# A change to a kernel

A Trainium2 kernel in Tile. Each change is traced through the code before it is run; then its result is given, and at the end why.

## The inputs

From the reference program:

~~~python
kernel_name = 'mk_decoder_postln_d1_seqx_r8_1e11f3'
~~~

The reference program's inputs, by name, type and shape:

~~~text
x: float32 [32, 64, 256]
ctx_512: float32 [32, 64, 64]
L0_attn_memory: float32 [256, 128]
L0_attn_Wq: float32 [1024, 256]
L0_attn_Wk: float32 [1024, 128]
L0_attn_Wv: float32 [1024, 128]
L0_attn_Wo: float32 [256, 1024]
L0_attn_log_beta: float32 [8]
L0_attn_g_state: float32 [256]
L0_attn_b_state: float32 [256]
L0_attn_g_mem: float32 [128]
L0_attn_b_mem: float32 [128]
L0_xattn_Wq: float32 [2048, 256]
L0_xattn_w_kc_q: float32 [16, 128, 192]
L0_xattn_w_kc_kv: float32 [16, 128, 64]
L0_xattn_W_qr: float32 [16, 192, 64]
L0_xattn_W_kr: float32 [16, 64, 64]
L0_xattn_Wo: float32 [256, 2048]
L0_ffn_weight: float32 [256, 256]
L0_ffn_scale_weight: float32 [256]
L0_ffn_bias: float32 [256]
~~~

## The kernel

This version passes the check below.

~~~python
from contextlib import ExitStack
import numpy as np
import concourse.bass as bass
import concourse.tile as tile
from concourse import mybir
from concourse.masks import make_identity
from concourse._compat import with_exitstack
F32 = mybir.dt.float32
AF = mybir.ActivationFunctionType
ALU = mybir.AluOpType
AX = mybir.AxisListType
PSUM = bass.MemoryType.PSUM
P = 128
NT = 2048
D = 256
NPAIR = NT // (2 * P)
H = 8
N = 256
MD = 128
STEPS = 3
NEWTON = 10
XG = 8
DC = 64
EPS = 1e-5
TOP = 8
GUESS = (-0.472, 2.806)
NS = D + H
SLACK = 1e-3
STREAMS = 4
TILES = 64
LAT = 0.15
WEIGH = 0.05
TAIL = 1.5
TAILS = 2
class Do:
    def __init__(self, *ops, take="", give="", lag=0.0):
        self.ops, self.take, self.give, self.lag = ops, take, give, lag
class Fork:
    def __init__(self, parts):
        self.parts = list(parts)
class Wait:
    def __init__(self, *events):
        self.events = events
class Tell:
    def __init__(self, event):
        self.event = event
class Rank:
    def __init__(self, rank):
        self.rank = rank
class Task:
    def __init__(self, gen, rank, ready, parent=None):
        self.gen, self.rank, self.ready, self.parent = gen, rank, ready, parent
        self.todo, self.children = None, 0
def arrange(parts, slots):
    free = dict.fromkeys(("pe", "act", "dve", "pool", "dma"), 0.0)
    slots = {k: [0.0] * n for k, n in slots.items()}
    told = {}
    tasks = []
    def advance(task, value=None):
        while True:
            try:
                step = task.gen.send(value)
            except StopIteration:
                tasks.remove(task)
                up = task.parent
                if up:
                    up.children -= 1
                    up.ready = max(up.ready, task.ready)
                    if not up.children:
                        advance(up)
                return
            value = None
            if isinstance(step, Tell):
                told[step.event] = task.ready
            elif isinstance(step, Rank):
                task.rank = step.rank
            elif isinstance(step, Fork):
                task.todo = None
                task.children = len(step.parts)
                for p in step.parts:
                    add(p, task.rank, task.ready, task)
                return
            else:
                task.todo = step
                return
    def add(gen, rank, ready, parent=None):
        task = Task(gen, rank, ready, parent)
        tasks.append(task)
        advance(task)
    for gen, rank, ready in parts:
        add(gen, rank, ready)
    while tasks:
        best = None
        for n, task in enumerate(tasks):
            do = task.todo
            if task.children or do is None:
                continue
            if isinstance(do, Wait):
                if all(e in told for e in do.events):
                    best = (-1.0, 0, n, task, None)
                    break
                continue
            start = task.ready
            for k in set(do.take):
                need = do.take.count(k)
                if len(slots[k]) < need:
                    start = None
                    break
                start = max(start, sorted(slots[k])[need - 1])
            if start is None:
                continue
            engines = []
            for op in do.ops:
                engines.append(min(op, key=lambda e: (max(start, free[e]) + op[e], op[e])))
            at = max([start] + [free[e] for e in engines[:1]])
            key = (at + WEIGH * task.rank, task.rank, n, task, engines)
            if best is None or key[:3] < best[:3]:
                best = key
        assert best, "no part can go on"
        _, _, _, task, engines = best
        do = task.todo
        if isinstance(do, Wait):
            task.ready = max([task.ready] + [told[e] for e in do.events])
            advance(task)
            continue
        start = task.ready
        for k in do.take:
            slots[k].sort()
            start = max(start, slots[k].pop(0))
        end = start
        for op, e in zip(do.ops, engines):
            free[e] = max(start, free[e]) + op[e]
            end = max(end, free[e])
        for k in do.give:
            slots[k].append(end)
        task.ready = end + LAT + do.lag
        advance(task, engines[0])
@with_exitstack
def decoder_kernel(ctx: ExitStack, tc: tile.TileContext, t: dict, out: bass.AP):
    nc = tc.nc
    engine = {"dve": nc.vector, "act": nc.scalar, "pool": nc.gpsimd}
    const = ctx.enter_context(tc.tile_pool(name="const", bufs=1))
    banks = ctx.enter_context(tc.tile_pool(name="banks", bufs=8, space=PSUM))
    small = ctx.enter_context(tc.tile_pool(name="small", bufs=4))
    tiles = ctx.enter_context(tc.tile_pool(name="tiles", bufs=TILES))
    nc.scalar.add_instruction(
        mybir.InstLoadActFuncSet(
            name=nc.get_next_instruction_name(), engine=mybir.EngineType.Activation, ins=[], outs=[], act_func_set_id=6
        )
    )
    ident = const.tile([P, P], F32, name="ident")
    make_identity(nc, ident)
    eps = const.tile([P, 1], F32, name="eps")
    nc.gpsimd.memset(eps, EPS)
    one = const.tile([P, 1], F32, name="one")
    nc.gpsimd.memset(one, 1.0)
    first = const.tile([P, 2 * H, TOP], F32, name="first")
    nc.gpsimd.memset(first, 1.0)
    nc.gpsimd.memset(first[:, :, 0:1], 0.0)
    inv_k = const.tile([P, 1, TOP], F32, name="inv_k")
    rsq_k = const.tile([P, 1, TOP], F32, name="rsq_k")
    for k in range(TOP):
        nc.gpsimd.memset(inv_k[:, :, k : k + 1], 1.0 / (k + 1))
        nc.gpsimd.memset(rsq_k[:, :, k : k + 1], float(1.0 / np.sqrt(k + 1)))
    WK = const.tile([P, 2, H, N], F32, name="WK")
    VK = const.tile([P, 2, H, N], F32, name="VK")
    VO = const.tile([P, 2, H, NS], F32, name="VO")
    B = const.tile([P, 2, XG * P], F32, name="B")
    C = const.tile([P, XG, D], F32, name="C")
    fw = const.tile([P, 2, D], F32, name="fw")
    fb = const.tile([P, D], F32, name="fb")
    gb = const.tile([P, 2, 2], F32, name="gb")
    gbm = const.tile([P, 2], F32, name="gbm")
    hb = const.tile([P, H], F32, name="hb")
    mnT = const.tile([P, N], F32, name="mnT")
    kvr = const.tile([P, NT // P, DC], F32, name="kvr")
    sums = const.tile([P, NPAIR, STEPS, 2, H], F32, name="sums")
    def new(shape, name):
        return tiles.tile(shape, F32, tag="u", name=name)
    def bank(shape, name):
        return banks.tile(shape, F32, tag="b", name=name)
    def copy(e, dst, src):
        if e == "act":
            nc.scalar.copy(dst, src)
        else:
            nc.vector.tensor_copy(dst, src)
    def moved(n):
        return {"act": 0.05 + 0.00084 * n, "dve": 0.065 + 0.00105 * n}
    def ln(dst, x2, w=D):
        st = small.tile([P, 2, 6], F32, tag="ln_st", name="ln_st")
        mv = small.tile([P, 2, 2], F32, tag="ln_mv", name="ln_mv")
        rs = small.tile([P, 2], F32, tag="ln_rs", name="ln_rs")
        tt = small.tile([P, 2], F32, tag="ln_tt", name="ln_tt")
        yield Do({"dve": 0.9})
        for j in range(2):
            nc.vector.bn_stats(st[:, j, :], x2[:, j, :])
            nc.vector.bn_aggr(mv[:, j, :], st[:, j, :])
        yield Do({"act": 0.25})
        nc.scalar.activation(rs, mv[:, :, 1], AF.Ln, bias=eps)
        nc.scalar.activation(rs, rs, AF.Exp, scale=-0.5)
        yield Do({"dve": 0.5})
        nc.vector.scalar_tensor_tensor(tt, mv[:, :, 1], EPS, rs, ALU.add, ALU.mult)
        nc.vector.scalar_tensor_tensor(tt, tt, -0.5, rs, ALU.mult, ALU.mult)
        nc.vector.scalar_tensor_tensor(rs, tt, 1.5, rs, ALU.add, ALU.mult)
        nc.vector.scalar_tensor_tensor(tt, mv[:, :, 0], -1.0, rs, ALU.mult, ALU.mult)
        e = yield Do({"pool": 0.8, "dve": 0.65})
        for j in range(2):
            engine[e].tensor_scalar(dst[:, j, :], x2[:, j, :], rs[:, j : j + 1], tt[:, j : j + 1], ALU.mult, ALU.add)
    def prepare_memory():
        yield Do({"dma": 1.0}, take="uu")
        mem = new([P, 2, MD], "mem")
        nc.sync.dma_start(mem, t["memory"].rearrange("(c p) d -> p c d", p=P))
        nc.scalar.dma_start(gbm[:, 0:1], t["g_mem"].rearrange("(p o) -> p o", o=1))
        nc.scalar.dma_start(gbm[:, 1:2], t["b_mem"].rearrange("(p o) -> p o", o=1))
        nc.scalar.dma_start(hb, t["log_beta"].partition_broadcast(P))
        yield Do({"dma": 3.0})
        mz = new([P, 2, MD], "mz")
        yield from ln(mz, mem)
        yield Do({"act": 0.2}, {"dve": 0.1})
        nc.scalar.activation(hb, hb, AF.Exp)
        nc.vector.tensor_scalar_mul(hb, hb, 0.5)
        yield Do({"pe": 0.4}, take="b")
        pt = bank([P, 4, P], "pt_mem")
        for c in range(2):
            nc.tensor.transpose(pt[:, c, :], mz[:, c, :], ident)
        yield Do({"act": 0.45}, give="buu")
        nc.scalar.activation(
            mnT, pt[:, 0:2, :].rearrange("p c n -> p (c n)"), AF.Identity, bias=gbm[:, 1:2], scale=gbm[:, 0:1]
        )
        yield Tell("mnT")
    def prepare_head(h):
        yield Do({"dma": 1.5}, take="uu")
        wqv = new([P, D + MD], f"wqv{h}")
        wko = new([P, MD + D], f"wko{h}")
        rows = slice(h * P, (h + 1) * P)
        nc.sync.dma_start(wko[:, 0:MD], t["Wk"][rows, :])
        nc.sync.dma_start(wqv[:, 0:D], t["Wq"][rows, :])
        nc.sync.dma_start(wqv[:, D : D + MD], t["Wv"][rows, :])
        nc.scalar.dma_start(wko[:, MD : MD + D], t["WoT"][rows, :])
        wo = wko[:, MD : MD + D]
        if h == 0:
            for c in range(2):
                nc.scalar.dma_start(gb[:, c, 0:1], t["g_state"][c * P : (c + 1) * P].rearrange("(p o) -> p o", o=1))
                nc.scalar.dma_start(gb[:, c, 1:2], t["b_state"][c * P : (c + 1) * P].rearrange("(p o) -> p o", o=1))
        yield Do({"pe": 0.65}, take="b")
        pg = bank([P, D + MD], f"pg{h}")
        nc.tensor.matmul(pg, wko[:, 0:MD], wqv, start=True, stop=True)
        e = yield Do(moved(D + MD), take="u", give="b")
        gp = new([P, D + MD], f"gp{h}")
        copy(e, gp, pg)
        yield Wait("mnT")
        yield Do({"pe": 0.86}, take="b")
        pk = bank([P, 2, N], f"pk{h}")
        for c in range(2):
            nc.tensor.matmul(pk[:, c, :], gp[:, c * P : (c + 1) * P], mnT, start=True, stop=True)
        e = yield Do({"act": 0.57, "dve": 0.66}, give="b")
        if e == "act":
            nc.scalar.activation(WK[:, :, h, :], pk, AF.Copy, scale=hb[:, h : h + 1])
        else:
            nc.vector.tensor_scalar_mul(WK[:, :, h, :], pk, hb[:, h : h + 1])
        yield Tell(("WK", h))
        yield Rank(0.5)
        yield Do({"pe": 0.86}, take="b")
        pr = bank([P, N + D], f"pr{h}")
        nc.tensor.matmul(pr[:, 0:N], gp[:, D : D + MD], mnT, start=True, stop=True)
        nc.tensor.matmul(pr[:, N : N + D], wqv[:, D : D + MD], wo, start=True, stop=True)
        yield Do({"act": 0.62}, take="u", give="buu")
        ru = new([P, N + D], f"ru{h}")
        nc.scalar.activation(ru[:, 0:N], pr[:, 0:N], AF.Copy, scale=hb[:, h : h + 1])
        nc.scalar.copy(ru[:, N : N + D], pr[:, N : N + D])
        for c in range(2):
            yield Do({"pe": 0.86}, take="b")
            pv = bank([P, N + D], f"pv{h}_{c}")
            nc.tensor.matmul(pv, mnT[:, c * P : (c + 1) * P], ru, start=True, stop=True)
            yield Do({"dve": 0.5}, {"act": 0.4}, give="b")
            last = small.tile([P, 1], F32, tag="last", name="last")
            nc.vector.tensor_scalar(last, pv[:, N - 1 : N], -1.0, 1.0, ALU.mult, ALU.add)
            nc.vector.tensor_scalar(VK[:, c, h, :], pv[:, 0:N], last, None, ALU.add)
            nc.scalar.copy(VO[:, c, h, 0:D], pv[:, N : N + D])
        yield Do({"pool": 0.1}, give="uu")
        nc.gpsimd.memset(VO[:, :, h, D:NS], 0.0)
        nc.gpsimd.memset(VO[:, :, h, D + h : D + h + 1], 1.0)
        yield Tell(("VK", h))
    def prepare_rest():
        yield Do({"dma": 1.0}, {"pool": 1.0}, take="u")
        fs = new([P, D], "fs")
        nc.gpsimd.dma_start(fw, t["fwT"].rearrange("(c p) o -> p c o", p=P))
        nc.gpsimd.dma_start(fs, t["fscale"].partition_broadcast(P))
        nc.gpsimd.dma_start(fb, t["fbias"].partition_broadcast(P))
        yield Do({"dma": 1.0}, {"pool": 1.0}, take="uuu")
        kv = [new([P, NT // P // 2, DC], f"kv{a}") for a in range(2)]
        cs = new([P, 2, DC], "cs")
        nc.gpsimd.dma_start(cs, t["rope"])
        for a in range(2):
            nc.gpsimd.dma_start(kv[a], t["kv"].rearrange("(a i p) d -> a p i d", a=2, p=P)[a])
        for c in range(2):
            yield Do({"pool": 0.7})
            nc.gpsimd.tensor_mul(fw[:, c, :], fw[:, c, :], fs)
        half = DC // 2
        wide = [P, NT // P // 2, half]
        for k in range(2):
            at = kvr[:, k * 8 : k * 8 + 8, :]
            yield Do({"pool": 2.0}, take="u")
            rot = new([P, NT // P // 2, DC], f"rot{k}")
            for a, b in ((0, half), (half, 0)):
                nc.gpsimd.tensor_mul(
                    rot[:, :, a : a + half],
                    kv[k][:, :, b : b + half],
                    cs[:, 1:2, a : a + half].to_broadcast(wide),
                )
            yield Do({"pool": 2.5}, give="uu")
            nc.gpsimd.tensor_mul(at, kv[k], cs[:, 0:1, :].to_broadcast([P, NT // P // 2, DC]))
            nc.gpsimd.tensor_add(at, at, rot)
        yield Do({"pool": 0.1}, give="uu")
        yield Tell("kv")
    def prepare_cross():
        for g in range(XG):
            yield Do({"dma": 3.0}, take="uuuuu")
            wq = new([P, 2, D], f"xwq{g}")
            wc = new([96, 2, 2, P], f"xwc{g}")
            wrk = new([64, 2, 192 + DC], f"xwr{g}")
            wo = new([P, 2, D], f"xwo{g}")
            mix = new([P, 8, DC], f"xmix{g}")
            wkv, e_sb, f_sb = mix[:, 0:2, :], mix[0:96, 2:6, :], mix[:, 6:8, :]
            wr, wkr = wrk[:, :, 0:192], wrk[:, :, 192:]
            rows = slice(g * 2 * P, (g + 1) * 2 * P)
            nc.sync.dma_start(wr, t["W_qrT"][g])
            nc.sync.dma_start(wkr, t["W_krT"][g])
            nc.sync.dma_start(wc, t["w_kc_qT"][g])
            nc.sync.dma_start(wq, t["xWq"][rows, :].rearrange("(h k) i -> k h i", k=P))
            nc.sync.dma_start(wkv, t["w_kc_kv"][2 * g : 2 * g + 2].rearrange("h k d -> k h d"))
            nc.sync.dma_start(wo, t["xWoT"][rows, :].rearrange("(h k) o -> k h o", k=P))
            yield Do({"pe": 0.45}, take="b")
            pe = bank([P, 512], f"pe{g}")
            for h in range(2):
                for c in range(2):
                    at = (2 * h + c) * DC
                    nc.tensor.matmul(
                        pe[0:96, at : at + DC], wr[:, h, c * 96 : (c + 1) * 96], wkr[:, h, :], start=True, stop=True
                    )
            e = yield Do(moved(4 * DC), give="b")
            copy(e, e_sb, pe[0:96, 0 : 4 * DC].rearrange("p (a d) -> p a d", d=DC))
            yield Do({"pe": 0.45}, take="b")
            pf = bank([P, 512], f"pf{g}")
            for h in range(2):
                for c in range(2):
                    nc.tensor.matmul(
                        pf[:, h * DC : (h + 1) * DC], wc[:, h, c, :], e_sb[:, 2 * h + c, :], start=(c == 0), stop=(c == 1)
                    )
            e = yield Do(moved(2 * DC), give="b")
            copy(e, f_sb, pf[:, 0 : 2 * DC].rearrange("p (a d) -> p a d", d=DC))
            yield Do({"pe": 0.45}, take="b")
            pb = bank([P, 512], f"pb{g}")
            for c in range(2):
                for h in range(2):
                    at = (2 * c + h) * DC
                    nc.tensor.matmul(
                        pb[:, at : at + DC], wq[:, h, c * P : (c + 1) * P], f_sb[:, h, :], start=True, stop=True
                    )
            e = yield Do(moved(2 * P), give="b")
            copy(e, B[:, :, g * P : (g + 1) * P], pb[:, 0 : 2 * P].rearrange("p (c d) -> p c d", d=P))
            yield Do({"pe": 0.6}, take="b")
            pc = bank([P, 512], f"pc{g}")
            for h in range(2):
                nc.tensor.matmul(pc[h * DC : (h + 1) * DC, 0:D], wkv[:, h, :], wo[:, h, :], start=True, stop=True)
            e = yield Do(moved(D), give="buuuuu")
            copy(e, C[:, g, :], pc[:, 0:D])
        yield Tell("cross")
    ROWS = 2 * H
    HP = H // 2
    class Rows:
        def __init__(self):
            self.tile = new([P, 4 * N // 2], "rows")
            self.top = self.tile[:, 0 : ROWS * TOP].rearrange("p (r k) -> p r k", k=TOP)
            self.at = ROWS * TOP
        def __call__(self, *shape):
            n = int(np.prod(shape)) if shape else ROWS
            assert self.at + n <= 2 * N
            a = self.tile[:, self.at : self.at + n]
            self.at += n
            return a.rearrange("p (a b) -> p a b", b=shape[1]) if shape else a
    def pairs(a):
        return a.rearrange("p (a k) -> p a k", k=2)
    def scores(s, rows, j, hp, operands):
        yield Do({"pe": 1.74}, take="b")
        ps = bank([P, 2, N], "ps")
        for k in range(2):
            left, right = operands(k)
            for c in range(2):
                nc.tensor.matmul(ps[:, k, :], left[:, c, :], right[:, c, :], start=(c == 0), stop=(c == 1))
        yield Do({"act": 0.48}, take="u", give="b")
        s[j][hp] = new([P, 2, N], "s")
        nc.scalar.copy(s[j][hp], ps)
        yield Do({"dve": 0.67})
        for k in range(2):
            nc.vector.max(rows.top[:, j * H + 2 * hp + k, :], s[j][hp][:, k, :])
    def guess(row):
        wide = [P, ROWS, TOP]
        top, x1 = row.top, row.top[:, :, 0:1]
        flat = lambda a: a.rearrange("p r k -> p (r k)")
        yield Do({"dve": 0.2}, take="u")
        work = new([P, 4, ROWS, TOP], "work")
        y, y2, m, q = (work[:, i] for i in range(4))
        nc.vector.tensor_tensor(y, top, x1.to_broadcast(wide), ALU.subtract)
        yield Do({"dve": 0.2}, {"pool": 0.36})
        nc.gpsimd.tensor_mul(y2, y, y)
        nc.vector.tensor_tensor_scan(flat(m), flat(first), flat(y), 0.0, ALU.mult, ALU.add)
        yield Do({"dve": 0.2}, {"pool": 0.36})
        nc.vector.tensor_tensor_scan(flat(q), flat(first), flat(y2), 0.0, ALU.mult, ALU.add)
        c1 = y2
        nc.gpsimd.tensor_tensor(c1, m, inv_k.to_broadcast(wide), ALU.mult)
        yield Do({"dve": 0.55}, lag=0.3)
        nc.vector.tensor_mul(m, m, c1)
        nc.vector.tensor_sub(m, m, q)
        nc.vector.tensor_scalar(m, m, 1.0, 1e-12, ALU.add, ALU.max)
        yield Do({"act": 0.35}, lag=0.2)
        nc.scalar.activation(m, m, AF.Ln)
        nc.scalar.activation(m, m, AF.Exp, scale=0.5)
        yield Do({"dve": 0.85}, lag=0.4)
        nc.vector.tensor_tensor(m, m, rsq_k.to_broadcast(wide), ALU.mult)
        nc.vector.tensor_sub(m, c1, m)
        nc.vector.tensor_tensor(m, m, y, ALU.min)
        tau = row(ROWS, 1)
        nc.vector.tensor_reduce(tau, m, AX.X, ALU.max)
        yield Do({"dve": 0.42}, give="u", lag=0.4)
        d = row()
        nc.vector.tensor_sub(d, y[:, :, TOP - 1], tau[:, :, 0])
        e = row()
        nc.vector.tensor_scalar(e, d, GUESS[1], GUESS[0], ALU.mult, ALU.add)
        nc.vector.scalar_tensor_tensor(e, e, 0.0, d, ALU.max, ALU.mult)
        a = row()
        nc.vector.scalar_tensor_tensor(a, tau[:, :, 0], -1.0, e, ALU.mult, ALU.subtract)
        return a
    def evaluate(s, bias, st):
        def part(j, hp):
            yield Do({"act": 0.8}, take="u")
            r = new([P, N, 2], "r")
            for k in range(2):
                at = j * H + 2 * hp + k
                nc.scalar.activation(r[:, :, k], s[j][hp][:, k, :], AF.Relu, bias=bias[:, at : at + 1])
            yield Do({"dve": 0.6}, give="u")
            nc.vector.bn_stats(st[:, j * HP + hp, :], r.rearrange("p n k -> p (n k)"))
        yield Fork(part(j, hp) for j in range(2) for hp in range(HP))
    def norm(st, row):
        mean, m2 = st[:, :, 1:5:3], st[:, :, 2:6:3]
        f = row(HP * 2, 2)
        nc.vector.scalar_tensor_tensor(f, mean, float(N), mean, ALU.mult, ALU.mult)
        nc.vector.tensor_add(f, f, m2)
        return mean, f
    def slope(st, a, row):
        yield Do({"dve": 0.4}, lag=0.4)
        mean, f = norm(st, row)
        g = row()
        nc.vector.tensor_mul(pairs(g), mean, pairs(a))
        nc.vector.reciprocal(g, g)
        yield Do({"act": 0.12}, {"dve": 0.1}, lag=0.1)
        lf = row()
        nc.scalar.activation(pairs(lf), f, AF.Ln)
        nc.vector.tensor_mul(pairs(g), f, pairs(g))
        yield Do({"dve": 0.1}, lag=0.1)
        e = row()
        nc.vector.scalar_tensor_tensor(e, lf, -1.0 / (2 * N), g, ALU.mult, ALU.mult)
        return g, e
    def threshold(s, row):
        x1 = row.top[:, :, 0]
        a = yield from guess(row)
        b = row()
        nc.vector.tensor_sub(b, a, x1)
        st = row(HP * 2, 6)
        yield from evaluate(s, b, st)
        g0, e0 = yield from slope(st, a, row)
        yield Do({"act": 0.12}, {"dve": 0.3})
        ex = row()
        nc.scalar.activation(ex, e0, AF.Exp)
        w = row()
        nc.vector.scalar_tensor_tensor(w, e0, 1e-20, g0, ALU.add, ALU.mult)
        nc.vector.reciprocal(w, w)
        yield Do({"dve": 0.2}, lag=0.2)
        a1 = row()
        nc.vector.tensor_mul(a1, a, ex)
        b = row()
        nc.vector.tensor_sub(b, a1, x1)
        yield from evaluate(s, b, st)
        g1, e1 = yield from slope(st, a1, row)
        yield Do({"dve": 0.8}, lag=0.8)
        c = row()
        nc.vector.tensor_sub(c, g0, g1)
        nc.vector.tensor_mul(c, c, w)
        nc.vector.scalar_tensor_tensor(c, c, 0.5, e1, ALU.mult, ALU.mult)
        nc.vector.tensor_scalar(c, c, 0.5, -0.5, ALU.min, ALU.max)
        nc.vector.scalar_tensor_tensor(c, c, 1.0, e1, ALU.subtract, ALU.mult)
        h = row()
        nc.vector.scalar_tensor_tensor(h, c, 0.5, c, ALU.mult, ALU.mult)
        nc.vector.tensor_sub(h, h, c)
        nc.vector.scalar_tensor_tensor(h, h, 1.0, a1, ALU.add, ALU.mult)
        b = row()
        nc.vector.tensor_sub(b, h, x1)
        return b
    def threshold_long(s, row):
        x1 = row.top[:, :, 0]
        yield Do({"dve": 0.1})
        b = row()
        nc.vector.tensor_scalar(b, x1, -1.0, 1.0, ALU.mult, ALU.add)
        at = row.at
        for it in range(NEWTON):
            row.at = at
            st = row(HP * 2, 6)
            yield from evaluate(s, b, st)
            yield Do({"dve": 1.0})
            mean, f = norm(st, row)
            d = row()
            rm = row()
            nc.vector.reciprocal(pairs(rm), mean)
            if it == NEWTON - 1:
                nc.vector.tensor_scalar(pairs(d), f, 1.0, 0.5, ALU.subtract, ALU.mult)
            else:
                nc.scalar.activation(pairs(d), f, AF.Ln)
                nc.scalar.activation(d, d, AF.Exp, scale=0.5)
                nc.vector.tensor_sub(pairs(d), f, pairs(d))
            nc.vector.scalar_tensor_tensor(d, d, -1.0 / N, rm, ALU.mult, ALU.mult)
            nc.vector.tensor_add(b, b, d)
        return b
    def transpose_pair(x2, name):
        pt = bank([P, 4, P], name)
        for c in range(2):
            for j in range(2):
                nc.tensor.transpose(pt[:, 2 * c + j, :], x2[:, j, c * P : (c + 1) * P], ident)
        return pt.rearrange("p (c j) n -> p c (j n)", c=2)
    xv = t["x"].rearrange("(q j p) d -> q p j d", j=2, p=P)
    ov = out.rearrange("(q j p) d -> q p j d", j=2, p=P)
    def step_part(q, step, s, b, rows, j, hp, y, acc):
        old = s[j][hp]
        at = j * H + 2 * hp
        e = yield Do({"dve": 0.53, "act": 0.8})
        for k in range(2):
            if e == "act":
                nc.scalar.activation(old[:, k, :], old[:, k, :], AF.Relu, bias=b[:, at + k : at + k + 1])
            else:
                nc.vector.tensor_scalar(old[:, k, :], old[:, k, :], b[:, at + k : at + k + 1], 0.0, ALU.add, ALU.max)
        yield Do({"pe": 0.44}, take="b", give="u")
        pt = bank([P, 4, P], "pt_w")
        for k in range(2):
            for c in range(2):
                nc.tensor.transpose(pt[:, 2 * k + c, :], old[:, k, c * P : (c + 1) * P], ident)
        yield Do({"act": 0.48}, take="u", give="b")
        wT = new([P, 2, 2, P], "wT")
        nc.scalar.activation(wT.rearrange("p h c n -> p (h c) n"), pt, AF.Square)
        if step < STEPS - 1:
            yield Wait(("VK", 2 * hp), ("VK", 2 * hp + 1))
            yield from scores(s, rows, j, hp, lambda k: (wT[:, k], VK[:, :, 2 * hp + k, :]))
            yield Do({"pool": 0.1}, give="u")
            nc.gpsimd.tensor_copy(sums[:, q, step, j, 2 * hp : 2 * hp + 2], s[j][hp][:, :, N - 1])
            return
        if hp:
            yield Wait(("po", q, j))
        yield Do({"pe": 1.78}, give="u", take="" if hp else "b")
        if not hp:
            acc[j].append(bank([P, NS], "po_a"))
            yield Tell(("po", q, j))
        po = acc[j][0]
        for k in range(2):
            for c in range(2):
                nc.tensor.matmul(
                    po,
                    wT[:, k, c, :],
                    VO[:, c, 2 * hp + k, :],
                    start=(len(acc[j]) == 1 and k == 0 and c == 0),
                    stop=(len(acc[j]) == HP and k == 1 and c == 1),
                )
        acc[j].append(hp)
        if len(acc[j]) == HP + 1:
            yield Do({"dve": 0.42}, give="b")
            nc.vector.tensor_add(y[:, j, :], po[:, 0:D], y[:, j, :])
            nc.vector.tensor_copy(sums[:, q, step, j, :], po[:, D:NS])
    def pair(q, find):
        yield Do({"dma": 0.5}, take="ixx")
        y = new([P, 2, D], f"x{q}")
        nc.sync.dma_start(y, xv[q])
        yield Do({"dma": 2.0}, take="u")
        z = new([P, 2, D], f"z{q}")
        yield from ln(z, y)
        yield Do({"pe": 0.44}, take="b")
        pt = transpose_pair(z, f"pt_z{q}")
        yield Do({"act": 0.9}, give="bu")
        zT = new([P, 2, 2 * P], f"zT{q}")
        for c in range(2):
            nc.scalar.activation(zT[:, c, :], pt[:, c, :], AF.Identity, bias=gb[:, c, 1:2], scale=gb[:, c, 0:1])
        yield Do({"pool": 0.0}, take="sr")
        s = [[None] * HP, [None] * HP]
        rows = Rows()
        def begin(j, hp):
            yield Wait(("WK", 2 * hp), ("WK", 2 * hp + 1))
            yield from scores(s, rows, j, hp, lambda k: (zT[:, :, j * P : (j + 1) * P], WK[:, :, 2 * hp + k, :]))
        yield Fork(begin(j, hp) for j in range(2) for hp in range(HP))
        for step in range(STEPS):
            b = yield from find(s, rows)
            if step < STEPS - 1:
                yield Do({"pool": 0.0}, take="r")
                rows = Rows()
            acc = [[], []]
            yield Fork(step_part(q, step, s, b, rows, j, hp, y, acc) for j in range(2) for hp in range(HP))
            yield Do({"pool": 0.0}, give="r")
        yield Do({"pool": 0.0}, give="sx")
        yield Do({"pool": 0.0}, take="t")
        yield Rank(q + TAIL)
        yield Wait("cross", "kv")
        yield from rest(q, y)
        yield Do({"pool": 0.0}, give="ixt")
    def cross_tile(i, j, xT, y):
        yield Do({"pool": 0.4}, take="ub")
        kvd = small.tile([P, 2, DC], F32, tag="kvd", name="kvd")
        nc.gpsimd.tensor_copy(kvd, kvr[:, i : i + 1, :].to_broadcast([P, 2, DC]))
        both = new([P, 2, 2, P], "kvb")
        bd, kvbd = both[:, 0], both[:, 1]
        nc.gpsimd.memset(bd, 0.0)
        yield Do({"pe": 0.11})
        pt = bank([P, 4, P], "pt_kv")
        nc.tensor.transpose(pt[:, 0, :], kvd.rearrange("p a d -> p (a d)"), ident)
        yield Do({"act": 0.35}, give="b")
        for a in range(2):
            rows = slice(a * DC, (a + 1) * DC)
            nc.scalar.copy(bd[rows, :, rows], pt[rows, 0, :].rearrange("p (b l) -> p b l", b=2))
        yield Do({"pe": 0.22}, take="b")
        pt = bank([P, 4, P], "pt_bd")
        for b in range(2):
            nc.tensor.transpose(pt[:, b, :], bd[:, b, :], ident)
        e = yield Do(moved(2 * P), give="b")
        copy(e, kvbd, pt[:, 0:2, :])
        cT = [None, None]
        def heads(g):
            yield Do({"pe": 1.75}, take="b")
            ps = bank([P, 4, P], "py")
            for k in range(4):
                at = (4 * g + k) * P
                for c in range(2):
                    nc.tensor.matmul(
                        ps[:, k, :], B[:, c, at : at + P], xT[:, c, j * P : (j + 1) * P], start=(c == 0), stop=(c == 1)
                    )
            e = yield Do(moved(512), take="u", give="b")
            yT = new([P, 4, P], "yT")
            copy(e, yT, ps)
            yield Do({"pe": 1.0}, take="b", give="u")
            ps = bank([P, 4, P], "px")
            for k in range(4):
                for b in range(2):
                    rows = slice(b * DC, (b + 1) * DC)
                    nc.tensor.matmul(ps[rows, k, :], yT[:, k, rows], bd[:, b, :], start=True, stop=True)
            yield Do({"dve": 1.2}, take="u", give="b")
            ex = new([P, 8, DC], "ex")
            psv = ps.rearrange("p k (h l) -> p (k h) l", h=2)
            mx = small.tile([P, 8, 1], F32, tag="xmx", name="xmx")
            nc.vector.tensor_reduce(mx, psv, AX.X, ALU.max)
            nc.vector.tensor_tensor(ex, psv, mx.to_broadcast([P, 8, DC]), ALU.subtract)
            yield Do({"act": 0.52})
            nc.scalar.activation(ex, ex, AF.Exp)
            yield Do({"dve": 0.75})
            sm = small.tile([P, 8, 1], F32, tag="xsm", name="xsm")
            nc.vector.tensor_reduce(sm, ex, AX.X, ALU.add)
            nc.vector.reciprocal(sm, sm)
            e = yield Do({"pool": 1.2, "dve": 0.6})
            engine[e].tensor_mul(ex, ex, sm.to_broadcast([P, 8, DC]))
            ef = ex.rearrange("p h l -> p (h l)")
            yield Do({"pe": 0.44}, take="b", give="u")
            pt = bank([P, 4, P], "pt_e")
            for k in range(4):
                nc.tensor.transpose(pt[:, k, :], ef[:, k * P : (k + 1) * P], ident)
            e = yield Do(moved(512), take="u", give="b")
            eT = new([P, 4, P], "eT")
            copy(e, eT, pt)
            yield Do({"pe": 0.87}, take="b", give="u")
            pc = bank([P, 4, P], "pctx")
            for b in range(2):
                cols = slice(b * DC, (b + 1) * DC)
                nc.tensor.matmul(pc[:, :, cols], kvbd[:, b, :], eT[:, :, cols], start=True, stop=True)
            e = yield Do(moved(512), take="u", give="b")
            cT[g] = new([P, 4, P], "cT")
            copy(e, cT[g], pc)
        yield Fork(heads(g) for g in range(2))
        yield Do({"pe": 3.5}, take="b", give="uuu")
        po = bank([P, D], "po_x")
        for g in range(XG):
            nc.tensor.matmul(po, cT[g // 4][:, g % 4, :], C[:, g, :], start=(g == 0), stop=(g == XG - 1))
        yield Do({"dve": 0.34}, give="b")
        nc.vector.tensor_add(y[:, j, :], po, y[:, j, :])
    def rest(q, y):
        yield from ln(y, y)
        yield Do({"pe": 0.44}, take="b")
        pt = transpose_pair(y, f"pt_x1{q}")
        e = yield Do(moved(512), take="u", give="b")
        xT = new([P, 2, 2 * P], f"x1T{q}")
        copy(e, xT, pt)
        yield Fork(cross_tile(2 * q + j, j, xT, y) for j in range(2))
        yield from ln(y, y)
        yield Do({"pe": 0.44}, take="b", give="u")
        pt = transpose_pair(y, f"pt_x2{q}")
        e = yield Do(moved(512), take="u", give="b")
        xT = new([P, 2, 2 * P], f"x2T{q}")
        copy(e, xT, pt)
        yield Do({"pe": 1.73}, {"pool": 0.9}, take="b", give="u")
        po = bank([P, 2, D], "po_f")
        for j in range(2):
            nc.gpsimd.tensor_add(y[:, j, :], y[:, j, :], fb)
            for c in range(2):
                nc.tensor.matmul(po[:, j, :], xT[:, c, j * P : (j + 1) * P], fw[:, c, :], start=(c == 0), stop=(c == 1))
        yield Do({"dve": 0.6}, take="u", give="b")
        nc.vector.tensor_add(y, po, y)
        o = new([P, 2, D], f"o{q}")
        yield from ln(o, y)
        yield Do({"dma": 0.5}, give="u")
        nc.sync.dma_start(ov[q], o)
    def run(find, before):
        slots = {"b": 8, "i": STREAMS + 2, "x": 2 * STREAMS + 3, "s": STREAMS}
        slots["r"] = 2 * STREAMS
        slots["t"] = TAILS
        slots["u"] = TILES - slots["x"] - slots["r"]
        if not before:
            before = [(told(), -1, 0.0)]
        arrange(before + [(pair(q, find), q, 0.0) for q in range(NPAIR)], slots)
    def told():
        for h in range(H):
            yield Tell(("WK", h))
            yield Tell(("VK", h))
        yield Tell("cross")
        yield Tell("kv")
    run(
        threshold,
        [(prepare_memory(), -3, 0.0)]
        + [(prepare_head(h), -2, 0.0) for h in range(H)]
        + [(prepare_rest(), -1, 0.0), (prepare_cross(), 0.6, 10.0)],
    )
    flat = sums.rearrange("p q s j h -> p (q s j h)")
    far = new([P, NPAIR * STEPS * ROWS], "far")
    good = small.tile([P, 1], F32, tag="good", name="good")
    nc.vector.tensor_scalar(far, flat, 1.0 - SLACK, None, ALU.is_ge)
    nc.vector.scalar_tensor_tensor(far, flat, 1.0 + SLACK, far, ALU.is_le, ALU.mult)
    nc.vector.tensor_reduce(good, far, AX.X, ALU.add)
    pn = bank([1, 1], "pn")
    nc.tensor.matmul(pn, good, one, start=True, stop=True)
    off = small.tile([1, 1], mybir.dt.int32, tag="off", name="off")
    nc.vector.tensor_scalar(off, pn, P * NPAIR * STEPS * ROWS - 0.5, None, ALU.is_le)
    again = nc.values_load(off[0:1, 0:1], min_val=0, max_val=1, skip_runtime_bounds_check_because="a comparison's result")
    with tc.If(again > 0):
        run(threshold_long, None)
def _arrays(a):
    f = np.ascontiguousarray
    xg = XG
    inv = (1.0 / np.float32(10000.0) ** (np.arange(0, DC, 2, dtype=np.float32) / np.float32(DC))).astype(np.float32)
    ang = np.arange(64, dtype=np.float32)[:, None] * inv[None, :]
    cos = np.repeat(np.cos(ang), 2, axis=-1)
    sin = np.repeat(np.sin(ang), 2, axis=-1)
    sin = np.concatenate([-sin[:, : DC // 2], sin[:, DC // 2 :]], axis=-1)
    rope = np.tile(np.stack([cos, sin], axis=1), (2, 1, 1)).astype(np.float32)
    return {
        "x": f(a["x"]).reshape(NT, D),
        "kv": f(a["ctx_512"]).reshape(NT, DC),
        "memory": f(a["L0_attn_memory"]),
        "Wq": f(a["L0_attn_Wq"]),
        "Wk": f(a["L0_attn_Wk"]),
        "Wv": f(a["L0_attn_Wv"]),
        "WoT": f(a["L0_attn_Wo"].T),
        "log_beta": f(a["L0_attn_log_beta"]),
        "g_state": f(a["L0_attn_g_state"]),
        "b_state": f(a["L0_attn_b_state"]),
        "g_mem": f(a["L0_attn_g_mem"]),
        "b_mem": f(a["L0_attn_b_mem"]),
        "xWq": f(a["L0_xattn_Wq"]),
        "w_kc_qT": f(a["L0_xattn_w_kc_q"].reshape(xg, 2, P, 2, 96).transpose(0, 4, 1, 3, 2)),
        "w_kc_kv": f(a["L0_xattn_w_kc_kv"]),
        "W_qrT": f(a["L0_xattn_W_qr"].reshape(xg, 2, 192, DC).transpose(0, 3, 1, 2)),
        "W_krT": f(a["L0_xattn_W_kr"].reshape(xg, 2, DC, DC).transpose(0, 3, 1, 2)),
        "xWoT": f(a["L0_xattn_Wo"].T),
        "fwT": f(a["L0_ffn_weight"].T),
        "fscale": f(a["L0_ffn_scale_weight"]),
        "fbias": f(a["L0_ffn_bias"]),
        "rope": f(rope),
    }
def kernel(**inputs):
    import concourse.bacc as _bacc
    from concourse.bass_utils import run_bass_kernel_spmd as _run
    nc = _bacc.Bacc("TRN2", target_bir_lowering=False, num_devices=1)
    arrays, args = {}, {}
    for name, a in _arrays({k: np.asarray(v) for k, v in inputs.items()}).items():
        arrays[f"in_{name}_dram"] = a
        args[name] = nc.dram_tensor(f"in_{name}_dram", a.shape, mybir.dt.from_np(a.dtype), kind="ExternalInput").ap()
    out = nc.dram_tensor("out_0_dram", (NT, D), F32, kind="ExternalOutput").ap()
    with tile.TileContext(nc) as tc:
        decoder_kernel(tc, args, out)
    r = _run(nc, [arrays], core_ids=[0])
    return np.asarray(r.results[0]["out_0_dram"]).reshape(32, 64, D)
~~~

## The check

Each version is built for the chip and then run in the instruction-level simulator with its race detector on. The run must end, and the outputs must be finite and agree with the reference within bounds. A version can fail by a data race, a semaphore race, a deadlock, NaN or inf, wrong values, a read of memory that it has not written, or a refusal by the build. The simulator fills memory that was never written with NaN and refuses most reads of bytes that still belong to an earlier tile. Tile gives a tile its slot at its first write; tiles of one tag take their slots in the order in which the code first writes them, while other ready work may be reordered; a deadlock over slots is found when the kernel is built.

## Change 1, to the kernel above

~~~diff
--- before.py
+++ after.py
@@ -643,8 +643,9 @@
             ps = bank([P, 4, P], "px")
             for k in range(4):
                 for b in range(2):
-                    rows = slice(b * DC, (b + 1) * DC)
-                    nc.tensor.matmul(ps[rows, k, :], yT[:, k, rows], bd[:, b, :], start=True, stop=True)
+                    for h in range(2):
+                        rows, own = slice(b * DC, (b + 1) * DC), slice(h * DC, (h + 1) * DC)
+                        nc.tensor.matmul(ps[rows, k, own], yT[own, k, rows], bd[own, b, own], start=True, stop=True)
             yield Do({"dve": 1.2}, take="u", give="b")
             ex = new([P, 8, DC], "ex")
             psv = ps.rearrange("p k (h l) -> p (k h) l", h=2)
~~~

### Trace

1. The diff has one hunk, in `heads(g)` inside `cross_tile`. The eight matmuls into `ps` (name "px", tag "b", shape [128, 4, 128] F32) become sixteen. An inner `for h in range(2)` narrows the output to `ps[rows, k, own]`, the stationary operand to `yT[own, k, rows]` and the moving operand to `bd[own, b, own]`. No pool, tag, `Do` or wait is altered.

2. Are the values the same? The old matmul contracted 128 partitions of `yT` against `bd[:, b, :]`. `cross_tile` fills `bd` by `nc.gpsimd.memset(bd, 0.0)`, then `nc.scalar.copy(bd[rows, :, rows], pt[rows, 0, :]...)` for a = 0 and 1. So `bd[0:64, b, 64:128]` and `bd[64:128, b, 0:64]` are zero. Old output column h*64+l is therefore the sum over partitions h*64 to h*64+63 only, which is what the new K=64 product computes. The arithmetic closes as equal.

3. Shapes and coverage. First trip k=0, b=0, h=0: `yT[0:64, 0, 0:64]` with `bd[0:64, 0, 0:64]` gives `ps[0:64, 0, 0:64]`. Next, h=1: `yT[64:128, 0, 0:64]` with `bd[64:128, 0, 64:128]` gives `ps[0:64, 0, 64:128]`. A middle trip, k=2, b=0, h=1, writes `ps[0:64, 2, 64:128]`. Last, k=3, b=1, h=1: `ps[64:128, 3, 64:128]` from partitions 64 to 127. Sixteen 64 by 64 blocks cover all of 128 by 512, so the `tensor_reduce` over `psv` reads no unwritten word. Both operands start on the same partition each time, at 0 or 64, and outputs start at 0 or 64; those are legal tile positions.

4. Do the flags damage earlier blocks? Each matmul has `start=True, stop=True`, so each clears written-bits over its bank and quadrants and overwrites its own columns. At h=1 the bits of the h=0 block are cleared, but its data stays, and nothing later accumulates onto it. PSUM as described in the Trainium skill ("PSUM — Partial Sum Buffer") clears bits and not data. This closes.

5. Who writes `yT` and `bd` before the reads? `copy(e, yT, ps)` fills all of `yT`; the memset and two scalar copies fill `bd`. The new slices are subsets of what the old matmuls read, under the same names, so no fresh read of unwritten bytes arises.

6. Can the new matmuls collide with one another? `ps` takes 4*128*4 = 2048 bytes per partition, exactly one bank. With h=0 the operands sit in partitions 0 to 63, which is row tile 0; with h=1 they sit in 64 to 127, which is row tile 64. For a fixed b both write partitions b*64 to b*64+63, the same two quadrants of that one bank. At b=0 that is quadrants 0 and 1, written by the first and second matmul back to back.

7. Does queue order separate them? The Trainium skill ("TensorE: Matmul & The Clock Gate") states that matmuls in distinct row groups run concurrently, starting about 4 ns apart. Its PSUM page says that different row tiles must not access one bank at the same time, that software must synchronise them, and that two TensorE writes from different row tiles of one tiling mode into one bank and quadrant raise the collision error at four or more fp32 columns. Here each writes 64 columns.

8. Does anything order the pair? Both are on `nc.tensor`, in one `ps` tile, with no instruction of another engine between them. Tile gives two instructions on TensorE queue order only, and its guarantee over banks excludes row tiles. No wait stands between h=0 and h=1, so the pair is left unordered in the same bank.

9. Is this pattern already in the passing kernel? The old px loop used K=128, so b chose only a column tile: disjoint quadrants, one row tile. The `pc{g}` matmuls likewise use K=128. The `pe{g}` matmuls start at partition 0 with K=64 and `pf{g}` with K=96, never at row 64. The row-64 tile is new with this hunk.

10. Weighing: values, shapes, coverage and initialisation close. The open fault is the bank conflict between h=0 and h=1, met at the first px block and repeated for every k and b on every schedule. The doubt left is whether the detector models concurrent row tiles. The forecast is a PSUM conflict reported as a data race.

Verdict before the run: it fails with a data race (chance of passing: 24 in 100).

### Result

The version failed with a data race.

~~~text
PsumBankConflict: PSUM bank conflict (core 0): PE WRITE(px_2848) and the earlier PE WRITE(px_2848) both use PSUM bank 1, partitions 0-31, and nothing orders them: the earlier instruction is PE instruction #721 and engine PE is only synchronized with PE instructions through #712. PSUM collision: two Tensor Engine matmuls from different row tiles (stationary operands at SBUF partitions 0 and 64, tiling mode 64x64) write the same PSUM bank quadrant (partitions 0-63 and 0-63) without ordering. The PE array runs different row tiles of one tiling mode concurrently; on trn2 this is NRT error 1004 (PSUM_COLLISION) at 4 or more fp32 columns per matmul and silently wrong sums at 1-2 columns.
Prior Instruction I-2849 :  PE Matmult wait:S[Activation_49]>=500 out=[dt.float32@px_2848_set:[[512, 64], [1, 64]]] in=[dt.float32@kvb_2546_set:[[512, 64], [1, 64]], dt.float32@yT_2833_set:[[512, 64], [1, 64]]] start_tensor_calc=True stop_tensor_calc=True tile_size=(64, 64) tile_position=(0, 0) 
Current Instruction I-2850 :  PE Matmult out=[dt.float32@px_2848_set+64:[[512, 64], [1, 64]]] in=[dt.float32@kvb_2546_set+32832:[[512, 64], [1, 64]], dt.float32@yT_2833_set+32768:[[512, 64], [1, 64]]] start_tensor_calc=True stop_tensor_calc=True tile_size=(64, 64) tile_position=(64, 0) 
~~~

## Trying a fix

Steps 6 to 8 found it: I-2849 at `tile_position=(0, 0)` and I-2850 at (64, 0) are the h=0 and h=1 matmuls into px_2848, bank 1, unordered. Each row tile needs its own bank, counted by the planner; no other printed matmul loop mixes row tiles.

~~~diff
--- before.py
+++ after.py
@@ -640,17 +640,20 @@
             yT = new([P, 4, P], "yT")
             copy(e, yT, ps)
-            yield Do({"pe": 1.0}, take="b", give="u")
-            ps = bank([P, 4, P], "px")
+            yield Do({"pe": 1.0}, take="bb", give="u")
+            ps = [bank([P, 4, DC], f"px{h}") for h in range(2)]
             for k in range(4):
                 for b in range(2):
                     for h in range(2):
                         rows, own = slice(b * DC, (b + 1) * DC), slice(h * DC, (h + 1) * DC)
-                        nc.tensor.matmul(ps[rows, k, own], yT[own, k, rows], bd[own, b, own], start=True, stop=True)
-            yield Do({"dve": 1.2}, take="u", give="b")
+                        nc.tensor.matmul(ps[h][rows, k, :], yT[own, k, rows], bd[own, b, own], start=True, stop=True)
+            yield Do({"dve": 1.2}, take="u", give="bb")
             ex = new([P, 8, DC], "ex")
-            psv = ps.rearrange("p k (h l) -> p (k h) l", h=2)
             mx = small.tile([P, 8, 1], F32, tag="xmx", name="xmx")
-            nc.vector.tensor_reduce(mx, psv, AX.X, ALU.max)
-            nc.vector.tensor_tensor(ex, psv, mx.to_broadcast([P, 8, DC]), ALU.subtract)
+            for h in range(2):
+                own = slice(h, 8, 2)
+                nc.vector.tensor_reduce(mx[:, own, :], ps[h], AX.X, ALU.max)
+                nc.vector.tensor_tensor(
+                    ex[:, own, :], ps[h], mx[:, own, :].to_broadcast([P, 4, DC]), ALU.subtract
+                )
             yield Do({"act": 0.52})
             nc.scalar.activation(ex, ex, AF.Exp)
~~~

Two live tiles never share a bank, so row tiles 0 and 64 now write apart. Each tile is filled on 128 partitions by 4*64 columns, and the strided views restore index 2*k+h in `ex`. `take="bb"` and `give="bb"` keep the count within eight banks and are taken at once, without holding one while awaiting another. The remaining risk is a shifted plan in which held `po_a` banks leave no part able to go on; a pass is likely. Chance of passing: 86 in 100.

The patched version passed the check.

The pass confirms that separate px banks remove the conflict, that the planner still finds an order, and that the outputs agree with the reference within bounds; the patched version was not run on a chip. The patch cures the fault and keeps the whole K=64 split. It gives up a second bank per block, with 1024 of 2048 bytes used in each, and one reduce and one subtract become two each. No other place to mend shows.

## Why change 1 failed

The deciding rule is on the Trainium skill's PSUM page: software must keep different row tiles from writing one bank and quadrant at the same time, even in disjoint columns. Before the change all 128 partitions were contracted, so one row tile spanned the array's height and `b` selected only disjoint output quadrants. The fault is not only the simulator's: that page reports error 1004 on trn2. This kernel on a chip: not run.

The trace in hindsight. The cause was reached: steps 6 to 8 decided it and hold. Step 10's doubt, whether the detector models concurrent row tiles, is settled by the first result. The equality of values in step 2 was not tested by that run, which stopped at the conflict; the patched version keeps the same K=64 products and agrees with the reference within bounds, which supports it.

To carry over. When matmuls of one tiling mode use different row tiles, for instance because a contraction is split into partition ranges 0-63 and 64-127, check whether they write the same PSUM bank and quadrant with only queue order between them, since queue order does not separate different row tiles of one tiling mode even when their columns are disjoint.
